# A change to a kernel

A Trainium2 kernel in raw Bass. Each change is traced through the code before it is run; then its result is given, and at the end why.

## The inputs

From the reference program:

~~~python
kernel_name = 'mk_flamingo_gated_d1_seqx_r4_56dd21'
~~~

The reference program's inputs, by name, type and shape:

~~~text
x: float32 [4, 512, 256]
ctx_768: float32 [4, 1601, 192]
g_xattn: float32 [1]
g_ffn: float32 [1]
L0_xattn_Wq: float32 [256, 256]
L0_xattn_bq: float32 [256]
L0_xattn_Wk: float32 [192, 256]
L0_xattn_bk: float32 [256]
L0_xattn_Wv: float32 [192, 256]
L0_xattn_bv: float32 [256]
L0_xattn_W1: float32 [256, 512]
L0_xattn_b1: float32 [512]
L0_xattn_W2: float32 [512, 256]
L0_xattn_b2: float32 [256]
L0_ffn_Wg_s: float32 [512, 256]
L0_ffn_Wu_s: float32 [512, 256]
L0_ffn_Wd_s: float32 [256, 512]
L0_ffn_Wg: float32 [8, 512, 256]
L0_ffn_Wu: float32 [8, 512, 256]
L0_ffn_Wd: float32 [8, 256, 512]
L0_ffn_Wr: float32 [8, 256]
L0_ffn_rb: float32 [8]
~~~

## The kernel

This version passes the check below. Parts that the changes do not touch are left out, as marked.

~~~python
from contextlib import ExitStack
import numpy as np
import concourse.bass as bass
from concourse import mybir
ALU = mybir.AluOpType
ACT = mybir.ActivationFunctionType
AX = mybir.AxisListType
F32 = mybir.dt.float32
F32R = mybir.dt.float32r
I32 = mybir.dt.int32
U32 = mybir.dt.uint32
P = 128
B, N, D = 4, 512, 256
M, C = 1601, 192
H, HD = 16, 16
F1 = 512
E = 8
DMA_RING = 4096
EPS = 1e-5
SCALE = HD ** -0.5
NT = N // P
TT = B * NT
MT = (M + P - 1) // P
MP = 1604
KCH = MP // 4
VJOBS = (MT + 1) // 2
SCH = 402
UNITS = B * H // 4
# ... lines 29 to 32 left out
NXB = 4
NYG = 4
EARLY = 10
GATHER_ORDER = list(range(EARLY, TT)) + list(range(EARLY))
LAST = slice(TT - NT, TT)
AT_LOGITS, AT_RANKS = 1, 2
STK = 3 * HD
# ... lines 40 to 46 stand in the diff
    if i < EARLY:
        return i
    return i - NBLK if i >= EARLY + NBLK else None
# ... lines 50 to 104 stand in the diff
            return whole.enter_context(nc.sbuf_tensor(name, shape, F32))
        x1 = kept("x1", [P, TT, D])
        stats, mv = kept("stats", [P, TT, 6]), kept("mv", [P, TT, 2])
# ... lines 108 to 113 left out
        cold = kept("cold", [P, 2 * MP])
        xn2 = parts[:, 0:TT * D].rearrange("p (t d) -> p t d", d=D)
        xn2T = parts[:, TT * D:2 * TT * D].rearrange("p (k n) -> p k n", k=2)
# ... lines 117 to 123 left out
def load_expert(sp, I, e, gu, down, done):
    for k in range(2):
        rows = slice(k * P, (k + 1) * P)
        sp.dma_start(gu[:, k, 0:F2], I["WgT"][e, rows, :]).then_inc(done, 16)
        sp.dma_start(gu[:, k, F2:2 * F2], I["WuT"][e, rows, :]).then_inc(done, 16)
    sp.dma_start(down, I["WdT"][e].rearrange("(k p) n -> p k n", p=P)).then_inc(done, 16)
def rstd_on_pool(nc, pool, tiles, mv, veps, rstd, power, ready, at, done, before):
    n = tiles.stop - tiles.start
    pool.wait_ge(ready, at)
    nc.gpsimd.tensor_scalar(veps[:, tiles], mv[:, tiles, 1], EPS, None, ALU.add).then_inc(done, 1)
    pool.wait_ge(done, before + 1)
    nc.gpsimd.tensor_tensor(rstd[:, tiles], veps[:, tiles], power[:, 0:n], ALU.pow).then_inc(done, 1)
# ... lines 136 to 170 stand in the diff
        kc = parts[:, 4 * N:4 * (N + MP)].rearrange("p (t c n) -> p t c n", t=2, c=2).bitcast(F32R)
        vp = sb("vp", [P, 2, MT, H, VW])
        kst = [sb(f"kst{i}", [P, 2, MP], F32R) for i in range(NKB)]
        qst = [sb(f"qst{i}", [P, 2, N], F32R) for i in range(NKB)]
        zeros = sb("zeros", [P, D])
        mpart = sb("mpart", [P, 4, NT, 4])
        mx = sb("mx", [P, 4, NT])
        mneg = sb("mneg", [16, P], F32R)
        probs = sb("probs", [P, NPB, 4, N])
        osb = sb("osb", [P, N])
        rden = sb("rden", [P, NT, 4])
        rspread = sb("rspread", [P, NT, 4, 32])
        on = sb("on", [P, 2, N])
        onc = sb("onc", [P, 2, N])
        h1 = sb("h1", [P, F1 // P, N])
        ytmp = sb("ytmp", [P, NT, D])
# ... lines 187 to 192 stand in the diff
        tanh_done = sem("tanh_done")
# ... lines 194 to 200 stand in the diff
        mx_ready = sem("mx_ready")
        st_full, exp_done, pv_done, pv_free = sem("st_full"), sem("exp_done"), sem("pv_done"), sem("pv_free")
        xn2_ready = sem("xn2_ready")
        ws_loaded = sem("ws_loaded")
# ... lines 205 to 211 stand in the diff
            def load_x(b):
                sp.dma_start(x1[:, b * NT:(b + 1) * NT, :],
# ... lines 214 to 237 stand in the diff
                    loaded = stack_loaded[u % NKB][p]
# ... lines 239 to 257 stand in the diff
            load_stacks(1)
            load_rows(0)
            load_ctx(1)
            for u in range(UNITS):
                b, hg = divmod(u, 4)
                if u + 2 < UNITS:
                    load_stacks(u + 2)
                if u > 0:
                    pack(u - 1)
                if u + 1 < UNITS:
                    load_rows(u + 1)
# ... lines 269 to 285 stand in the diff
                                    pattern=[[-32, 4]], channel_multiplier=1).then_inc(pool_ready, 1)
            nc.gpsimd.memset(zeros[:], 0.0)
            nc.gpsimd.memset(vp[:, :, :, :, HD:VW].rearrange("p c m h o -> p (c m h) o"), 1.0)
            for i in range(NKB):
                last = nc.gpsimd.memset(kst[i][:].bitcast(F32), 1.0)
            last.then_inc(pool_ready, 1)
# ... lines 292 to 296 left out
            for u in range(UNITS):
                if u % 4 == 1 and u // 4 + 2 < B:
                    make_rstd(u // 4 + 2)
# ... lines 300 to 317 stand in the diff
                             (b2[:], I["b2"].partition_broadcast(P)),
                             (gates[:, 0:1], I["g_xattn"].partition_broadcast(P)),
                             (gates[:, 1:2], I["g_ffn"].partition_broadcast(P)),
                             (wr[:], I["WrT"].rearrange("(k p) e -> p k e", p=P)),
                             (rb[:], I["rb"].partition_broadcast(P))):
                act.dma_start(dst, src).then_inc(w_loaded, 16)
            act.wait_ge(qk_loaded, 16 * QK_LOADS)
# ... lines 325 to 375 stand in the diff
                    pe.wait_ge(xn_ready, NT * (b + 1))
                    for t in range(NT):
# ... lines 378 to 384 stand in the diff
                elif kind == "K":
                    _, b, dt, q = job
                    pe.wait_ge(ctx_loaded, 64 * (b + 1))
                    for k, (w, c) in enumerate(((wk0, c0), (wk1, c1))):
                        last = nc.tensor.matmul(slot[:, 0:KCH], w[:, dt * P:(dt + 1) * P],
                                                c[:, q * KCH:(q + 1) * KCH], start=(k == 0), stop=(k == 1))
                elif kind == "V":
                    _, b, g = job
                    if (b, g) == (0, 0):
                        pe.wait_ge(w_loaded, 16 * W_LOADS)
                    for mt in range(2 * g, min(2 * g + 2, MT)):
                        w, i = key_rows(mt), mt % 2
# ... lines 397 to 410 stand in the diff
                elif kind == "SUM":
                    pe.wait_ge(pv_free, job[1] + 2)
                    for t in range(NT):
                        last = nc.tensor.matmul(slot[:, 4 * t:4 * t + 4], osb[:, t * P:(t + 1) * P],
                                                sel[:], start=True, stop=True)
                elif kind == "DIV":
# ... lines 417 to 421 left out
                elif kind == "XT2":
                    _, b, k = job
                    pe.wait_ge(xn2_ready, NT * (b + 1))
                    for t in range(NT):
                        last = nc.tensor.transpose(slot[:, t * P:(t + 1) * P],
# ... lines 427 to 433 stand in the diff
                            last = nc.tensor.matmul(slot[:, t * E:(t + 1) * E], xn2T[:, k, at:at + P],
                                                    wr[:, k, :], start=(k == 0), stop=(k == 1))
                elif kind == "W1":
                    _, b, f = job
                    for half in range(2):
                        pe.wait_ge(packed[half], 64 * 2 * (b + 1))
                    for k in range(2):
                        last = nc.tensor.matmul(slot, w1[:, k, f * P:(f + 1) * P], onc[:, k, :],
# ... lines 442 to 463 stand in the diff
                b, hg = divmod(u, 4)
# ... lines 465 to 496 stand in the diff
            parts = [0]
            def own(ins):
# ... lines 499 to 504 stand in the diff
                for i in range(b * NT, (b + 1) * NT):
                    last = nc.vector.bn_stats(stats[:, i, :], x1[:, i, :])
                own(last)
                for i in range(b * NT, (b + 1) * NT):
                    last = nc.vector.bn_aggr(mv[:, i, :], stats[:, i, :])
                last.then_inc(var_ready, 1)
            statistics(0)
# ... lines 512 to 517 stand in the diff
                                            ALU.subtract, ALU.mult).then_inc(xn_ready, 1)
            def second_norm():
# ... lines 520 to 527 left out
                for u in range(UNITS - NKB, UNITS):
                    for loaded in stack_loaded[u % NKB]:
                        dve.wait_ge(loaded, STACK_LOADS * (u // NKB + 1))
                dve.wait_ge(rstd_ready, 2 * B + 2)
# ... lines 532 to 629 stand in the diff
    with ExitStack() as ctx:
        def sb(name, shape, dt=F32):
            return ctx.enter_context(nc.sbuf_tensor(name, shape, dt))
        def sem(name):
            return ctx.enter_context(nc.semaphore(name))
# ... lines 635 to 665 left out
        w_e = [sem(f"w_e{e}") for e in range(E)]
        consts = sem("consts")
        ln = sem("ln")
        sq = sem("sq")
        xn2_ready, turned, xn2T_ready = sem("xn2_ready"), sem("turned"), sem("xn2T_ready")
        logits_full, logits_ready, exp_ready = sem("logits_full"), sem("logits_ready"), sem("exp_ready")
        owner_ready = sem("owner_ready")
        cnt_ready, rank_full, slots_ready = sem("cnt_ready"), sem("rank_full"), sem("slots_ready")
        step = sem("step")
        scattered = sem("scattered")
        gu_full, silu_done, h_ready = sem("gu_full"), sem("silu_done"), sem("h_ready")
        ht_full, ht_copied, y_full, y_out = sem("ht_full"), sem("ht_copied"), sem("y_full"), sem("y_out")
        t_full, xt_ready = sem("t_full"), sem("xt_ready")
        xb_loaded = [sem(f"xb_loaded{i}") for i in range(NXB)]
        y_stored = [sem(f"y_stored{i}") for i in range(NXB)]
        gathered = [sem(f"gathered{i}") for i in range(NYG)]
        combined, out_done = sem("combined"), sem("out_stored")
# ... lines 683 to 685 left out
        def _(sp):
            for e in range(E):
                load_expert(sp, I, e, wgu[:, e], wd[:, e], w_e[e])
            def load_block(r):
                if r >= NXB:
                    sp.wait_ge(t_full, r - NXB + 1)
                sp.dma_start(xb[:, r % NXB, :], xg_dram[r * P:(r + 1) * P, :]).then_inc(xb_loaded[r % NXB], 16)
            sp.wait_ge(scattered, 16 * 2 * TT)
            for r in range(NXB - 1):
                load_block(r)
            for r in range(NBLK):
                if r + NXB - 1 < NBLK:
                    load_block(r + NXB - 1)
                sp.wait_ge(y_out, EARLY + r + 1)
                sp.dma_start(yg_dram[r * P:(r + 1) * P, :], ysb[:, r % NXB, :]).then_inc(y_stored[r % NXB], 16)
            for n, t in enumerate(GATHER_ORDER[TT - EARLY:]):
                sp.wait_ge(combined, TT - EARLY + n + 1)
                sp.dma_start(O["out"][t // NT, (t % NT) * P:(t % NT + 1) * P, :], x1[:, t, :]).then_inc(out_done, 16)
            for n, t in enumerate(range(EARLY, TT)):
                sp.wait_ge(y_out, EARLY + NBLK + n + 1)
                sp.dma_start(O["out"][t // NT, (t % NT) * P:(t % NT + 1) * P, :], x1[:, t, :]).then_inc(out_done, 16)
            sp.wait_ge(out_done, 16 * TT)
        @block.gpsimd
        def _(pool):
# ... lines 710 to 732 left out
        def _(act):
# ... lines 734 to 738 left out
            def take_ht(i):
# ... lines 740 to 742 left out
                nc.scalar.activation(hT[:, i % 2].rearrange("p k n -> p (k n)"), ht_ps[:, i % 2, :],
                                     ACT.Copy).then_inc(ht_copied, 1)
            for i in range(JOBS + 1):
# ... lines 746 to 749 left out
                if i == AT_LOGITS:
                    act.wait_ge(logits_ready, 1)
                    nc.scalar.activation(prob[:], logit[:], ACT.Exp, scale=-1.0).then_inc(exp_ready, 1)
        @block.tensor
        def _(pe):
# ... lines 755 to 769 left out
            def ranks():
# ... lines 771 to 773 left out
                at, n = TT * E, TT * E
# ... lines 775 to 837 left out
        def _(dve):
# ... lines 839 to 883 left out
            def make_slots():
# ... lines 885 to 887 left out
                src, reach = 0, 1
                while reach < TT:
# ... lines 890 to 892 left out
                    src, reach = 1 - src, 2 * reach
# ... lines 894 to 922 left out
            def take_y(i):
# ... lines 924 to 930 left out
                if t is not None:
                    dst = acc[:, t, :]
                else:
                    dst = ysb[:, r % NXB, :]
# ... lines 935 to 950 left out
            for i in range(JOBS + 2):
# ... lines 952 to 961 left out
                if i >= late:
                    steps = TT - EARLY
# ... lines 964 to 967 left out
def score_at(q):
    return q * SCH if q < 3 else MP - SCH
# ... lines 970 to 1003 left out
~~~

## The check

Each version is built for the chip and then run in the instruction-level simulator with its race detector on. The run must end, and the outputs must be finite and agree with the reference within bounds. A version can fail by a data race, a semaphore race, a deadlock, NaN or inf, wrong values, a read of memory that it has not written, or a refusal by the build. The simulator fills memory that was never written with NaN and refuses most reads of bytes that still belong to an earlier tile. The race detector takes semaphore waits and drains, with what follows from them, as order. Queue order serves between TensorE's matmuls and transposes, except in the row-tile case below; on another engine it does not order a compute instruction's write after an earlier compute instruction's read, whatever the distance. It also counts as data races, when nothing orders them, two engines on one PSUM bank and 32-partition quadrant, reads included; two matmuls from different row tiles of one tiling mode into one bank and quadrant; and two Pool instructions in which different Q7 cores both read or both write the same 16 partitions, the cores being counted from each operand's start partition. A wait on an engine's compute instruction covers its earlier compute instructions. Most reads of SBUF or PSUM bytes last written under another tensor's name are refused, padding included.

## Change 1, to the kernel above

~~~diff
--- before.py
+++ after.py
@@ -40,7 +40,8 @@
 NKB = 3
 NPB = 2
 LEAD = 3
-NSLOT = 4
+NS = 3
+NW = 4
 NST = 3
 VW = HD + 1
 def tile_of(i):
@@ -50,55 +51,56 @@
 def key_rows(mt):
     return min(P, M - mt * P)
 def schedule():
-    def proj(b):
-        return ([("XT", b, dt) for dt in range(2)] + [("Q", b, dt) for dt in range(2)],
-                [("K", b, dt, q) for dt in range(2) for q in range(4)],
-                [("V", b, g) for g in range(VJOBS)])
     def scores(u):
-        return [("S", u, 2 * p + j, t, q) for p in range(2) for t in range(NT) for q in range(4) for j in range(2)]
-    qj, k, v = proj(0)
-    prologue = k + qj + v + scores(0) + [("MX", 0)]
-    jobs = [[] for _ in range(UNITS * MT)]
+        return [("S", u, p, t, q) for p in range(2) for t in range(NT) for q in range(4)]
+    def x_jobs(b):
+        return [("XT", b, dt) for dt in range(2)], [("Q", b, dt) for dt in range(2)]
+    def k_jobs(b):
+        return [("K", b, dt, q) for dt in range(2) for q in range(4)]
+    def v_jobs(b):
+        return [("V", b, g) for g in range(VJOBS)]
+    chunks = [[] for _ in range(UNITS * MT)]
+    early = scores(0)
     for u in range(1, UNITS):
-        chunks, start = scores(u), MT * (u - 1) - LEAD
-        for n, chunk in enumerate(chunks):
-            at = start + n * MT // len(chunks)
+        start = MT * (u - 1) - LEAD
+        for n, chunk in enumerate(scores(u)):
+            at = start + n * MT // len(scores(u))
             if at < 0:
-                prologue.append(chunk)
+                early.append(chunk)
             else:
-                jobs[at].append(chunk)
-        jobs[start + MT].append(("MX", u))
+                chunks[at].append(chunk)
+    others = [[] for _ in range(UNITS * MT)]
     for u in range(UNITS):
         b, hg = divmod(u, 4)
-        extra = {}
+        at = {mt: others[MT * u + mt] for mt in range(MT)}
         if u > 0:
-            extra[1], extra[2] = [("SUM", u - 1)], [("DIV", u - 1)]
+            at[2].append(("SUM", u - 1))
+            at[4].append(("DIV", u - 1))
+        if u + 1 < UNITS:
+            at[MT - LEAD].append(("MX", u + 1))
+        if hg == 0 and b > 0:
+            for f, mt in enumerate((7, 8, 9, 11)):
+                at[mt].append(("W1", b - 1, f))
+            at[12].append(("W2", b - 1, 0))
+        if hg == 1 and b > 0:
+            at[0].append(("W2", b - 1, 1))
+        if hg == 1 and b + 1 < B:
+            xt, q = x_jobs(b + 1)
+            for mt, job in zip((1, 3, 5, 6, 7, 8, 9, 11, 12), xt + q + k_jobs(b + 1)):
+                at[mt].append(job)
+        if hg == 2 and b + 1 < B:
+            for mt, job in zip((0, 1, 3, 5, 6, 7, 8, 9, 11, 12), k_jobs(b + 1)[5:] + v_jobs(b + 1)):
+                at[mt].append(job)
         if u == UNITS - 1:
             for n in range(B - 1):
-                extra[7 + 2 * n] = [("XT2", n, 0), ("XT2", n, 1)]
-                extra[8 + 2 * n] = [("LG", n)]
-        if hg == 0 and b > 0:
-            for f in range(F1 // P):
-                extra[5 + f] = [("W1", b - 1, f)]
-            extra[10], extra[11] = [("W2", b - 1, 0)], [("W2", b - 1, 1)]
-        if b + 1 < B:
-            qj, k, v = proj(b + 1)
-            if hg == 1:
-                extra[3], extra[5], extra[6] = qj[0:2], qj[2:3], qj[3:4]
-                for n in range(5):
-                    extra[8 + n] = k[n:n + 1]
-            if hg == 2:
-                extra[0] = k[5:6]
-                extra[1], extra[3] = extra[1] + k[6:7], k[7:8]
-                for n in range(VJOBS):
-                    extra[4 + n] = v[n:n + 1]
-        for mt, more in extra.items():
-            jobs[MT * u + mt] += more
-    steps = [(m // MT, m % MT, sorted(jobs[m], key=lambda job: job[0] != "S")) for m in range(UNITS * MT)]
+                for mt, job in zip((3 * n + 5, 3 * n + 6, 3 * n + 7), (("XT2", n, 0), ("XT2", n, 1), ("LG", n))):
+                    at[min(mt, MT - 1)].append(job)
+    xt, q = x_jobs(0)
+    first = k_jobs(0) + xt + q + v_jobs(0)
     b = B - 1
-    epilogue = ([("SUM", UNITS - 1), ("DIV", UNITS - 1)] + [("W1", b, f) for f in range(F1 // P)] +
-                [("W2", b, 0), ("W2", b, 1)])
-    return prologue, steps, epilogue
+    last = ([("SUM", UNITS - 1), ("DIV", UNITS - 1)] + [("W1", b, f) for f in range(F1 // P)] +
+            [("W2", b, 0), ("W2", b, 1)])
+    return first, early, [(m // MT, m % MT, chunks[m], others[m]) for m in range(UNITS * MT)], last
 def build(nc, I, O):
     with ExitStack() as whole:
         def kept(name, shape):
@@ -136,35 +138,45 @@
 def attention(nc, I, x1, stats, mv, veps, power, rstd, tg, ident, xg_dram,
               parts, cold, shared):
     xn2, xn2T, wgu_s, wd_s, wr, rb, logit = shared
-    prologue, steps, epilogue = schedule()
-    order = list(prologue)
-    for _, _, jobs in steps:
-        order += jobs
-    order += epilogue
-    slot_of = {job: n for n, job in enumerate(order)}
+    first, early, steps, last_jobs = schedule()
+    order = first + [("MX", 0)] + [job for _, _, _, jobs in steps for job in jobs] + last_jobs
+    place = {job: n for n, job in enumerate(order)}
+    inner = range(len(first) + 1, len(order) - len(last_jobs))
+    def bank(n):
+        return 0 if n in inner else n % NW
+    before_in_bank = {}
+    held = {}
+    for n in range(len(order)):
+        if bank(n) in held:
+            before_in_bank[n] = order[held[bank(n)]]
+        held[bank(n)] = n
+    by_act = [job for job in order if job[0] in ("XT", "V", "W1")]
+    by_dve = [job for job in order if job[0] not in ("XT", "V", "W1")]
     leading = [job for job in order if job[0] in ("Q", "K")]
-    def hi_count(job):
-        return leading.index(job) + 1
+    freed = {job: n + 1 for jobs in (by_act, by_dve) for n, job in enumerate(jobs)}
+    hi_count = {job: n + 1 for n, job in enumerate(leading)}
+    pairs = early + [pair for _, _, chunk, _ in steps for pair in chunk]
+    pair_at = {pair: n for n, pair in enumerate(pairs)}
     def count(job):
-        return slot_of[job] + 1
+        return place[job] + 1
     with ExitStack() as ctx:
         def sb(name, shape, dt=F32):
             return ctx.enter_context(nc.sbuf_tensor(name, shape, dt))
         def sem(name):
             return ctx.enter_context(nc.semaphore(name))
-        ring = ctx.enter_context(nc.psum_tensor("ring", [P, NSLOT, 512], F32))
-        st_ps = ctx.enter_context(nc.psum_tensor("st_ps", [P, NST, 512], F32))
+        s_ps = ctx.enter_context(nc.psum_tensor("s_ps", [P, NS, 512], F32))
+        work = ctx.enter_context(nc.psum_tensor("work", [P, NW, 512], F32))
         pv_ps = ctx.enter_context(nc.psum_tensor("pv_ps", [P, 512], F32))
         gates = sb("gates", [P, 2])
         sel = sb("sel", [P, 4])
         wq = sb("wq", [P, 2, D])
-        wk0, wk1 = sb("wk0", [P, D]), sb("wk1", [C - P, D])
-        wv0, wv1 = sb("wv0", [P, D]), sb("wv1", [C - P, D])
+        wk0, wk1 = sb("wk0", [P, D]), sb("wk1", [P, D])
+        wv0, wv1 = sb("wv0", [P, D]), sb("wv1", [P, D])
         bq, bk, b1 = sb("bq", [P, 2]), sb("bk", [P, 2]), sb("b1", [P, F1 // P])
-        bv, b2 = sb("bv", [P, D]), sb("b2", [P, D])
+        b2 = sb("b2", [P, D])
         w1 = sb("w1", [P, 2, F1])
         w2 = sb("w2", [P, F1 // P, D])
-        c0, c1 = cold[:, 0:MP], cold[0:C - P, MP:2 * MP]
+        c0, c1 = cold[:, 0:MP], cold[:, MP:2 * MP]
         xn = sb("xn", [P, NT, D])
         xnT = sb("xnT", [P, 2, N])
         qc = parts[:, 0:4 * N].rearrange("p (t c n) -> p t c n", t=2, c=2).bitcast(F32R)
@@ -187,6 +199,7 @@
         x_loaded, w_loaded = [sem(f"x_loaded{b}") for b in range(B)], sem("w_loaded")
         qk_loaded = sem("qk_loaded")
         ctx_loaded = sem("ctx_loaded")
+        padded = sem("padded")
         packed = [sem("packed0"), sem("packed1")]
         pool_ready = sem("pool_ready")
         var_ready, rstd_ready = sem("var_ready"), sem("rstd_ready")
@@ -194,7 +207,8 @@
         spread_ready = sem("spread_ready")
         hi_ready = sem("hi_ready")
         xn_ready = sem("xn_ready")
-        ring_full, ring_free = sem("ring_full"), sem("ring_free")
+        s_full, s_free = sem("s_full"), sem("s_free")
+        job_full, free_act, free_dve = sem("job_full"), sem("free_act"), sem("free_dve")
         dve_part = sem("dve_part")
         stack_loaded = [[sem(f"stack_loaded{i}_{p}") for p in range(2)] for i in range(NKB)]
         row_loaded = [sem(f"row_loaded{i}") for i in range(NKB)]
@@ -205,7 +219,7 @@
         x1_ready = sem("x1_ready")
         zeroed = sem("zeroed")
         QK_LOADS, W_LOADS = 5, 11
-        STACK_LOADS = 16 * 2 * 6
+        STACK_LOADS = 16 * 2 * 4
         block = ctx.enter_context(nc.Block())
         @block.sync
         def _(sp):
@@ -214,24 +228,24 @@
                              I["x"][b].rearrange("(t p) d -> p t d", p=P)).then_inc(x_loaded[b], 16)
             def load_ctx(b):
                 if b > 0:
-                    sp.wait_ge(ring_full, count(("V", b - 1, VJOBS - 1)))
+                    sp.wait_ge(job_full, count(("V", b - 1, VJOBS - 1)))
                 for dst, r0, r1 in ((c0, 0, P), (c1, P, C)):
-                    sp.dma_start(dst[:, 0:M], I["ctxT"][b, r0:r1, :]).then_inc(ctx_loaded, 16)
-                    sp.dma_start(dst[:, M:MP], I["ctxT"][b, r0:r1, 2 * M - MP:M]).then_inc(ctx_loaded, 16)
+                    sp.dma_start(dst[0:r1 - r0, 0:M], I["ctxT"][b, r0:r1, :]).then_inc(ctx_loaded, 16)
+                    sp.dma_start(dst[0:r1 - r0, M:MP], I["ctxT"][b, r0:r1, 2 * M - MP:M]).then_inc(ctx_loaded, 16)
             load_ctx(0)
             for b in range(B):
                 load_x(b)
             def pack(u):
-                sp.wait_ge(ring_free, count(("DIV", u)))
+                sp.wait_ge(free_dve, freed["DIV", u])
                 b, hg = divmod(u, 4)
                 if hg == 0 and b > 0:
-                    sp.wait_ge(ring_full, count(("W1", b - 1, F1 // P - 1)))
+                    sp.wait_ge(job_full, count(("W1", b - 1, F1 // P - 1)))
                 for h in range(4):
                     at = 64 * (hg % 2) + HD * h
                     sp.dma_start(onc[at:at + HD, hg // 2, :], on[32 * h:32 * h + HD, u % 2, :]).then_inc(packed[u % 2], 16)
             def load_stacks(u):
                 b, hg = divmod(u, 4)
-                sp.wait_ge(ring_free, max(count(("K", b, 1, 3)), count(("Q", b, 1))))
+                sp.wait_ge(free_dve, max(freed["K", b, 1, 3], freed["Q", b, 1]))
                 if u >= NKB:
                     sp.wait_ge(st_full, 4 * MT * (u - NKB + 1))
                 for p in range(2):
@@ -239,19 +253,22 @@
                     for j in range(2):
                         head = 4 * hg + 2 * p + j
                         dt, r = head // 8, HD * (head % 8)
-                        for g, (qpart, kpart) in enumerate(((0, 0), (0, 1), (1, 0))):
-                            at = 64 * j + HD * g
-                            sp.dma_start(kst[u % NKB][at:at + HD, p, :].bitcast(F32),
-                                         kc[r:r + HD, dt, kpart, :].bitcast(F32)).then_inc(loaded, 16)
-                            sp.dma_start(qst[u % NKB][at:at + HD, p, :].bitcast(F32),
-                                         qc[r:r + HD, dt, qpart, :].bitcast(F32)).then_inc(loaded, 16)
+                        both, third = slice(64 * j, 64 * j + 2 * HD), slice(64 * j + 2 * HD, 64 * j + STK)
+                        sp.dma_start(kst[u % NKB][both, p, :].bitcast(F32),
+                                     kc[r:r + HD, dt].bitcast(F32)).then_inc(loaded, 16)
+                        sp.dma_start(qst[u % NKB][both, p, :].bitcast(F32),
+                                     qc[r:r + HD, dt, 0:1, :].to_broadcast([HD, 2, N]).bitcast(F32)).then_inc(loaded, 16)
+                        sp.dma_start(kst[u % NKB][third, p, :].bitcast(F32),
+                                     kc[r:r + HD, dt, 0, :].bitcast(F32)).then_inc(loaded, 16)
+                        sp.dma_start(qst[u % NKB][third, p, :].bitcast(F32),
+                                     qc[r:r + HD, dt, 1, :].bitcast(F32)).then_inc(loaded, 16)
             def load_rows(u):
-                sp.wait_ge(ring_free, count(("MX", u)))
+                sp.wait_ge(free_dve, freed["MX", u])
                 for h in range(4):
                     at = 64 * (h % 2) + STK
                     sp.dma_start(qst[u % NKB][at:at + 1, h // 2, :].rearrange("o (t n) -> o t n", n=P).bitcast(F32),
                                  mneg[NT * h:NT * (h + 1), :].bitcast(F32)).then_inc(row_loaded[u % NKB], 16)
-            sp.wait_ge(pool_ready, 5)
+            sp.wait_ge(pool_ready, 6)
             sp.dma_start(xg_dram.rearrange("(j p) d -> p j d", p=P),
                          zeros[:, None, :].to_broadcast([P, NBLK, D])).then_inc(zeroed, 16)
             load_stacks(0)
@@ -269,17 +286,18 @@
                 if hg == 2 and b + 2 < B:
                     load_ctx(b + 2)
                 if u == UNITS - 2:
-                    sp.wait_ge(ring_full, count(("V", B - 1, VJOBS - 1)))
+                    sp.wait_ge(job_full, count(("V", B - 1, VJOBS - 1)))
                     load_expert(sp, I, E, wgu_s, wd_s, ws_loaded)
             pack(UNITS - 1)
             sp.wait_ge(zeroed, 16)
             sp.wait_ge(ws_loaded, 80)
         @block.gpsimd
         def _(pool):
+            nc.gpsimd.memset(c1[64:P, :], 1.0).then_inc(pool_ready, 1)
             nc.gpsimd.memset(power[:], -0.5)
             nc.gpsimd.memset(ident[:], 0.0).then_inc(pool_ready, 1)
             nc.gpsimd.memset(sel[:], 0.0).then_inc(pool_ready, 1)
-            pool.wait_ge(pool_ready, 2)
+            pool.wait_ge(pool_ready, 3)
             nc.gpsimd.affine_select(out=ident[:], in_=ident[:], compare_op=ALU.not_equal, fill=1.0, base=0,
                                     pattern=[[-1, P]], channel_multiplier=1).then_inc(pool_ready, 1)
             nc.gpsimd.affine_select(out=sel[:], in_=sel[:], compare_op=ALU.not_equal, fill=1.0, base=-HD,
@@ -300,18 +318,19 @@
                 if u == UNITS - 1:
                     rstd_on_pool(nc, pool, slice(0, TT - NT), mv, veps, rstd, power, var_ready, B + 1,
                                  rstd_ready, 2 * B)
-                pool.wait_ge(ring_free, count(("SUM", u)))
+                pool.wait_ge(free_dve, freed["SUM", u])
                 nc.gpsimd.tensor_copy(rspread[:], rden[:, :, :, None].to_broadcast([P, NT, 4, 32])
                                       ).then_inc(spread_ready, 1)
         @block.scalar
         def _(act):
-            for dst, src in ((wk0[:], I["Wk"][0:P, :]), (wk1[:], I["Wk"][P:C, :]),
+            for dst, src in ((wk0[:], I["Wk"][0:P, :]), (wk1[0:C - P, :], I["Wk"][P:C, :]),
                              (bk[:], I["bk"]),
                              (wq[:], I["Wq"].rearrange("(k p) n -> p k n", p=P)),
                              (bq[:], I["bq"])):
                 act.dma_start(dst, src).then_inc(qk_loaded, 16)
-            for dst, src in ((wv0[:], I["Wv"][0:P, :]), (wv1[:], I["Wv"][P:C, :]),
-                             (bv[:], I["bv"].partition_broadcast(P)),
+            act.wait_ge(padded, 2)
+            for dst, src in ((wv0[:], I["Wv"][0:P, :]), (wv1[0:C - P, :], I["Wv"][P:C, :]),
+                             (wv1[C - P:C - P + 1, :], I["bv"].partition_broadcast(1)),
                              (w1[:], I["W1"].rearrange("(k p) n -> p k n", p=P)),
                              (w2[:], I["W2"].rearrange("(k p) n -> p k n", p=P)),
                              (b1[:], I["b1"]),
@@ -325,51 +344,78 @@
             def take_pv(u):
                 act.wait_ge(pv_done, MT * (u + 1))
                 if u > 0:
-                    act.wait_ge(ring_free, count(("DIV", u - 1)))
+                    act.wait_ge(free_dve, freed["DIV", u - 1])
                 nc.scalar.activation(osb[:], pv_ps[:], ACT.Copy).then_inc(pv_free, 1)
-            def take_hi(job):
-                if job[0] not in ("Q", "K"):
-                    return
-                b = job[1]
-                dt = job[2]
-                if job[0] == "Q" and dt == 0 and b > 0:
-                    u = 4 * b - 1
-                    for loaded in stack_loaded[u % NKB]:
-                        act.wait_ge(loaded, STACK_LOADS * (u // NKB + 1))
-                act.wait_ge(ring_full, count(job))
-                slot = ring[:, slot_of[job] % NSLOT]
-                if job[0] == "Q":
-                    last = nc.scalar.activation(qc[:, dt, 0, :], slot, ACT.Identity, bias=bq[:, dt:dt + 1])
-                else:
-                    q = job[3]
-                    last = nc.scalar.activation(kc[:, dt, 0, q * KCH:(q + 1) * KCH], slot[:, 0:KCH], ACT.Identity,
-                                                bias=bk[:, dt:dt + 1])
-                last.then_inc(hi_ready, 1)
-            for job in prologue:
-                take_hi(job)
+            def take(job):
+                kind, b = job[0], job[1]
+                slot = work[:, bank(place[job])]
+                if kind == "Q":
+                    dt = job[2]
+                    if dt == 0 and b > 0:
+                        u = 4 * b - 1
+                        for loaded in stack_loaded[u % NKB]:
+                            act.wait_ge(loaded, STACK_LOADS * (u // NKB + 1))
+                    act.wait_ge(job_full, count(job))
+                    nc.scalar.activation(qc[:, dt, 0, :], slot, ACT.Identity, bias=bq[:, dt:dt + 1]
+                                         ).then_inc(hi_ready, 1)
+                elif kind == "K":
+                    _, b, dt, q = job
+                    act.wait_ge(job_full, count(job))
+                    nc.scalar.activation(kc[:, dt, 0, q * KCH:(q + 1) * KCH], slot[:, 0:KCH], ACT.Identity,
+                                         bias=bk[:, dt:dt + 1]).then_inc(hi_ready, 1)
+                elif kind == "XT":
+                    if b > 0:
+                        act.wait_ge(job_full, count(("Q", b - 1, 1)))
+                    act.wait_ge(job_full, count(job))
+                    nc.scalar.activation(xnT[:, job[2], :], slot, ACT.Copy).then_inc(free_act, 1)
+                elif kind == "V":
+                    _, b, g = job
+                    mts = min(2, MT - 2 * g)
+                    w = key_rows(2 * g + mts - 1)
+                    if b >= 2 and g == 0:
+                        act.wait_ge(pv_done, 4 * MT * (b - 1))
+                    act.wait_ge(job_full, count(job))
+                    nc.scalar.activation(vp[0:w, b % 2, 2 * g:2 * g + mts, :, 0:HD],
+                                         slot[0:w, 0:mts * D].rearrange("p (m h d) -> p m h d", h=H, d=HD), ACT.Copy
+                                         ).then_inc(free_act, 1)
+                elif kind == "W1":
+                    f = job[2]
+                    if b > 0:
+                        act.wait_ge(job_full, count(("W2", b - 1, 1)))
+                    act.wait_ge(job_full, count(job))
+                    nc.scalar.activation(h1[:, f, :], slot, ACT.Relu, bias=b1[:, f:f + 1]).then_inc(free_act, 1)
+            for job in first:
+                take(job)
             act.wait_ge(w_loaded, 16 * W_LOADS)
             nc.scalar.activation(tg[:], gates[:], ACT.Tanh).then_inc(tanh_done, 1)
-            for u in range(UNITS):
-                for mt in range(MT):
-                    w, m = key_rows(mt), MT * u + mt
-                    for h in range(4):
-                        act.wait_ge(st_full, 4 * m + h + 1)
-                        if h == 0 and m >= NPB:
-                            act.wait_ge(pv_done, m - NPB + 1)
-                        nc.scalar.activation(probs[0:w, m % NPB, h, :], st_ps[0:w, (4 * m + h) % NST, :], ACT.Exp,
-                                             scale=SCALE).then_inc(exp_done, 1)
-                    if mt == 0 and u > 0:
-                        take_pv(u - 1)
-                    for job in steps[m][2]:
-                        take_hi(job)
+            for u, mt, _, jobs in steps:
+                w, m = key_rows(mt), MT * u + mt
+                for h in range(4):
+                    act.wait_ge(st_full, 4 * m + h + 1)
+                    if h == 0 and m >= NPB:
+                        act.wait_ge(pv_done, m - NPB + 1)
+                    nc.scalar.activation(probs[0:w, m % NPB, h, :], work[0:w, 1 + (4 * m + h) % NST, :], ACT.Exp,
+                                         scale=SCALE).then_inc(exp_done, 1)
+                    if h == 1:
+                        for job in jobs:
+                            take(job)
+                if mt == 0 and u > 0:
+                    take_pv(u - 1)
             take_pv(UNITS - 1)
+            for job in last_jobs:
+                take(job)
         @block.tensor
         def _(pe):
+            def free_bank(job):
+                if job in by_act:
+                    pe.wait_ge(free_act, freed[job])
+                else:
+                    pe.wait_ge(free_dve, freed[job])
             def do(job):
-                n = slot_of[job]
-                slot = ring[:, n % NSLOT]
-                if n >= NSLOT:
-                    pe.wait_ge(ring_free, n - NSLOT + 1)
+                n = place[job]
+                slot = work[:, bank(n)]
+                if n in before_in_bank:
+                    free_bank(before_in_bank[n])
                 kind = job[0]
                 if kind == "XT":
                     _, b, dt = job
@@ -378,7 +424,7 @@
                         last = nc.tensor.transpose(slot[:, t * P:(t + 1) * P], xn[:, t, dt * P:(dt + 1) * P], ident[:])
                 elif kind == "Q":
                     _, b, dt = job
-                    pe.wait_ge(ring_free, count(("XT", b, 1)))
+                    pe.wait_ge(free_act, freed["XT", b, 1])
                     for k in range(2):
                         last = nc.tensor.matmul(slot, wq[:, k, dt * P:(dt + 1) * P], xnT[:, k, :],
                                                 start=(k == 0), stop=(k == 1))
@@ -397,14 +443,6 @@
                         for k, (c, wv) in enumerate(((c0, wv0), (c1, wv1))):
                             last = nc.tensor.matmul(slot[0:w, i * D:(i + 1) * D], c[:, mt * P:mt * P + w], wv[:, :],
                                                     start=(k == 0), stop=(k == 1))
-                elif kind == "S":
-                    _, u, h, t, q = job
-                    if h % 2 == 0 and (t, q) == (0, 0):
-                        pe.wait_ge(stack_loaded[u % NKB][h // 2], STACK_LOADS * (u // NKB + 1))
-                    at = 64 * (h % 2)
-                    last = nc.tensor.matmul(slot[:, 0:SCH], qst[u % NKB][at:at + STK, h // 2, t * P:(t + 1) * P],
-                                            kst[u % NKB][at:at + STK, h // 2, score_at(q):score_at(q) + SCH],
-                                            start=True, stop=True)
                 elif kind == "MX":
                     pe.wait_ge(mx_ready, job[1] + 1)
                     last = nc.tensor.transpose(slot[0:16, 0:P], mx[:].rearrange("p h t -> p (h t)"), ident[:])
@@ -427,7 +465,7 @@
                                                    xn2[:, b * NT + t, k * P:(k + 1) * P], ident[:])
                 elif kind == "LG":
                     b = job[1]
-                    pe.wait_ge(ring_free, count(("XT2", b, 1)))
+                    pe.wait_ge(free_dve, freed["XT2", b, 1])
                     for t in range(NT):
                         at = (b * NT + t) * P
                         for k in range(2):
@@ -442,22 +480,33 @@
                                                 start=(k == 0), stop=(k == 1))
                 elif kind == "W2":
                     _, b, half = job
-                    pe.wait_ge(ring_free, count(("W1", b, F1 // P - 1)))
+                    pe.wait_ge(free_act, freed["W1", b, F1 // P - 1])
                     for i in range(2):
                         t = 2 * half + i
                         for k in range(F1 // P):
                             last = nc.tensor.matmul(slot[:, i * D:(i + 1) * D], h1[:, k, t * P:(t + 1) * P],
                                                     w2[:, k, :], start=(k == 0), stop=(k == F1 // P - 1))
-                last.then_inc(ring_full, 1)
+                last.then_inc(job_full, 1)
+            def score(pair):
+                _, u, p, t, q = pair
+                if (t, q) == (0, 0):
+                    pe.wait_ge(stack_loaded[u % NKB][p], STACK_LOADS * (u // NKB + 1))
+                for j in range(2):
+                    n = 2 * pair_at[pair] + j
+                    rows = slice(64 * j, 64 * j + STK)
+                    if n >= NS:
+                        pe.wait_ge(s_free, n - NS + 1)
+                    nc.tensor.matmul(s_ps[:, n % NS, 0:SCH], qst[u % NKB][rows, p, t * P:(t + 1) * P],
+                                     kst[u % NKB][rows, p, score_at(q):score_at(q) + SCH],
+                                     start=True, stop=True).then_inc(s_full, 1)
             def st(u, mt, h):
                 w, idx = key_rows(mt), 4 * (MT * u + mt) + h
                 if mt == 0 and h == 0:
                     pe.wait_ge(row_loaded[u % NKB], 64 * (u // NKB + 1))
                 if idx >= NST:
                     pe.wait_ge(exp_done, idx - NST + 1)
-                at = 64 * (h % 2)
-                rows = slice(at, at + STK + 1)
-                nc.tensor.matmul(st_ps[0:w, idx % NST, :], kst[u % NKB][rows, h // 2, mt * P:mt * P + w],
+                rows = slice(64 * (h % 2), 64 * (h % 2) + STK + 1)
+                nc.tensor.matmul(work[0:w, 1 + idx % NST, :], kst[u % NKB][rows, h // 2, mt * P:mt * P + w],
                                  qst[u % NKB][rows, h // 2, :], start=True, stop=True).then_inc(st_full, 1)
             def pv(m):
                 u, mt = divmod(m, MT)
@@ -465,32 +514,39 @@
                 w = key_rows(mt)
                 pe.wait_ge(exp_done, 4 * (m + 1))
                 if mt == 0:
-                    pe.wait_ge(ring_free, count(("V", b, VJOBS - 1)))
+                    pe.wait_ge(free_act, freed["V", b, VJOBS - 1])
                     pe.wait_ge(pv_free, u + 1)
                 for h in range(4):
                     last = nc.tensor.matmul(pv_ps[32 * h:32 * h + VW, :], vp[0:w, b % 2, mt, 4 * hg + h, :],
                                             probs[0:w, m % NPB, h, :], start=(mt == 0), stop=(mt == MT - 1))
                 last.then_inc(pv_done, 1)
-            pe.wait_ge(pool_ready, 4)
+            pe.wait_ge(pool_ready, 5)
+            pe.wait_ge(padded, 2)
             pe.wait_ge(qk_loaded, 16 * QK_LOADS)
-            for job in prologue:
+            for job in first:
                 do(job)
-            for u, mt, jobs in steps:
-                chunks = [job for job in jobs if job[0] == "S"]
-                others = [job for job in jobs if job[0] != "S"]
-                for p in range(2):
-                    for job in chunks[2 * p:2 * p + 2]:
-                        do(job)
-                    for j in range(2):
-                        st(u, mt, 2 * p + j)
-                for job in chunks[4:]:
+            for pair in early[:2 * 16]:
+                score(pair)
+            do(("MX", 0))
+            for pair in early[2 * 16:]:
+                score(pair)
+            pe.wait_ge(free_dve, freed["MX", 0])
+            pe.wait_ge(free_act, freed["V", 0, VJOBS - 1])
+            for u, mt, chunk, jobs in steps:
+                for pair in chunk[0:1]:
+                    score(pair)
+                for h in range(2):
+                    st(u, mt, h)
+                for job in jobs:
                     do(job)
+                for pair in chunk[1:]:
+                    score(pair)
+                for h in range(2, 4):
+                    st(u, mt, h)
                 if MT * u + mt > 0:
                     pv(MT * u + mt - 1)
-                for job in others:
-                    do(job)
             pv(MT * UNITS - 1)
-            for job in epilogue:
+            for job in last_jobs:
                 do(job)
         @block.vector
         def _(dve):
@@ -499,6 +555,8 @@
                 parts[0] += 1
                 ins.then_inc(dve_part, 1)
                 dve.wait_ge(dve_part, parts[0])
+            nc.vector.memset(wk1[64:P, :], 0.0).then_inc(padded, 1)
+            nc.vector.memset(wv1[64:P, :], 0.0).then_inc(padded, 1)
             nc.vector.memset(pv_ps[:], 0.0).then_inc(pv_free, 1)
             def statistics(b):
                 dve.wait_ge(x_loaded[b], 16)
@@ -512,6 +570,8 @@
             dve.wait_ge(qk_loaded, 16 * QK_LOADS)
             def normalise(b):
                 dve.wait_ge(rstd_ready, 2 * b + 2)
+                if b > 0:
+                    dve.wait_ge(job_full, count(("XT", b - 1, 1)))
                 for t in range(NT):
                     i = b * NT + t
                     nc.vector.tensor_scalar(xn[:, t, :], x1[:, i, :], mv[:, i, 0:1], rstd[:, i:i + 1],
@@ -532,98 +592,95 @@
                 for t in tiles:
                     nc.vector.tensor_scalar(xn2[:, t, :], x1[:, t, :], mv[:, t, 0:1], rstd[:, t:t + 1],
                                             ALU.subtract, ALU.mult).then_inc(xn2_ready, 1)
+            def top_of(pair):
+                _, u, p, t, q = pair
+                if (p, t, q) == (0, 0, 0) and u >= 1:
+                    dve.wait_ge(mx_ready, u)
+                for j in range(2):
+                    n = 2 * pair_at[pair] + j
+                    dve.wait_ge(s_full, n + 1)
+                    nc.vector.tensor_reduce(mpart[:, 2 * p + j, t, q:q + 1], s_ps[:, n % NS, 0:SCH], AX.X, ALU.max
+                                            ).then_inc(s_free, 1)
+                if (p, t, q) == (1, NT - 1, 3):
+                    dve.wait_ge(s_free, n + 1)
+                    if u >= 1:
+                        dve.wait_ge(job_full, count(("MX", u - 1)))
+                    nc.vector.tensor_reduce(mx[:], mpart[:], AX.X, ALU.max).then_inc(mx_ready, 1)
             def do(job):
-                n = slot_of[job]
-                slot = ring[:, n % NSLOT]
+                slot = work[:, bank(place[job])]
                 kind = job[0]
-                if kind == "XT" and job[2] == 0:
-                    normalise(job[1])
-                    if job[1] + 1 < B:
-                        statistics(job[1] + 1)
-                dve.wait_ge(ring_full, n + 1)
-                if kind == "XT":
-                    nc.vector.tensor_copy(xnT[:, job[2], :], slot).then_inc(ring_free, 1)
-                elif kind == "LG":
+                if kind in ("XT", "V", "W1"):
+                    return
+                dve.wait_ge(job_full, count(job))
+                if kind == "LG":
                     at = job[1] * NT
                     nc.vector.tensor_tensor(logit[:, at:at + NT], slot[:, 0:NT * E].rearrange("p (t e) -> p t e", e=E),
                                             rb[:, None, :].to_broadcast([P, NT, E]), ALU.add
-                                            ).then_inc(ring_free, 1)
+                                            ).then_inc(free_dve, 1)
                 elif kind == "XT2":
                     _, b, k = job
-                    nc.vector.tensor_copy(xn2T[:, k, b * N:(b + 1) * N], slot).then_inc(ring_free, 1)
+                    nc.vector.tensor_copy(xn2T[:, k, b * N:(b + 1) * N], slot).then_inc(free_dve, 1)
                 elif kind == "Q":
                     _, b, dt = job
-                    dve.wait_ge(hi_ready, hi_count(job))
+                    dve.wait_ge(hi_ready, hi_count[job])
                     nc.vector.scalar_tensor_tensor(out=qc[:, dt, 1, :], in0=slot, scalar=bq[:, dt:dt + 1],
                                                    in1=qc[:, dt, 0, :].bitcast(F32), op0=ALU.add, op1=ALU.subtract
-                                                   ).then_inc(ring_free, 1)
+                                                   ).then_inc(free_dve, 1)
                 elif kind == "K":
                     _, b, dt, q = job
                     cols = slice(q * KCH, (q + 1) * KCH)
-                    dve.wait_ge(hi_ready, hi_count(job))
+                    dve.wait_ge(hi_ready, hi_count[job])
                     nc.vector.scalar_tensor_tensor(out=kc[:, dt, 1, cols], in0=slot[:, 0:KCH], scalar=bk[:, dt:dt + 1],
                                                    in1=kc[:, dt, 0, cols].bitcast(F32), op0=ALU.add, op1=ALU.subtract
-                                                   ).then_inc(ring_free, 1)
-                elif kind == "V":
-                    _, b, g = job
-                    mts = min(2, MT - 2 * g)
-                    w = key_rows(2 * g + mts - 1)
-                    if (b, g) == (0, 0):
-                        dve.wait_ge(w_loaded, 16 * W_LOADS)
-                    if b >= 2 and g == 0:
-                        dve.wait_ge(pv_done, 4 * MT * (b - 1))
-                    for i in range(mts):
-                        last = nc.vector.tensor_tensor(
-                            vp[0:w, b % 2, 2 * g + i, :, 0:HD],
-                            slot[0:w, i * D:(i + 1) * D].rearrange("p (h d) -> p h d", d=HD),
-                            bv[0:w].rearrange("p (h d) -> p h d", d=HD), ALU.add)
-                    last.then_inc(ring_free, 1)
-                elif kind == "S":
-                    _, u, h, t, q = job
-                    if (h, t, q) == (0, 0, 0) and u >= 1:
-                        dve.wait_ge(mx_ready, u)
-                    last = nc.vector.tensor_reduce(mpart[:, h, t, q:q + 1], slot[:, 0:SCH], AX.X, ALU.max)
-                    last.then_inc(ring_free, 1)
-                    if (h, t, q) == (3, NT - 1, 3):
-                        dve.wait_ge(ring_free, n + 1)
-                        nc.vector.tensor_reduce(mx[:], mpart[:], AX.X, ALU.max).then_inc(mx_ready, 1)
+                                                   ).then_inc(free_dve, 1)
                 elif kind == "MX":
                     u = job[1]
                     if u >= 1:
                         dve.wait_ge(row_loaded[(u - 1) % NKB], 64 * ((u - 1) // NKB + 1))
-                    nc.vector.tensor_scalar(mneg[:], slot[0:16, 0:P], -1.0, None, ALU.mult).then_inc(ring_free, 1)
+                    nc.vector.tensor_scalar(mneg[:], slot[0:16, 0:P], -1.0, None, ALU.mult).then_inc(free_dve, 1)
                 elif kind == "SUM":
-                    nc.vector.reciprocal(rden[:].rearrange("p t h -> p (t h)"), slot[:, 0:16]).then_inc(ring_free, 1)
+                    nc.vector.reciprocal(rden[:].rearrange("p t h -> p (t h)"), slot[:, 0:16]).then_inc(free_dve, 1)
                 elif kind == "DIV":
                     u = job[1]
                     if u >= 2:
                         dve.wait_ge(packed[u % 2], 64 * (u // 2))
-                    nc.vector.tensor_tensor(on[:, u % 2, :], osb[:], slot, ALU.mult).then_inc(ring_free, 1)
-                elif kind == "W1":
-                    f = job[2]
-                    nc.vector.tensor_scalar(h1[:, f, :], slot, b1[:, f:f + 1], 0.0, ALU.add, ALU.max
-                                            ).then_inc(ring_free, 1)
+                    nc.vector.tensor_tensor(on[:, u % 2, :], osb[:], slot, ALU.mult).then_inc(free_dve, 1)
                 elif kind == "W2":
                     _, b, half = job
                     for i in range(2):
                         last = nc.vector.tensor_tensor(ytmp[:, 2 * half + i, :], slot[:, i * D:(i + 1) * D], b2[:],
                                                        ALU.add)
-                    last.then_inc(ring_free, 1)
-                    dve.wait_ge(ring_free, n + 1)
+                    last.then_inc(free_dve, 1)
+                    dve.wait_ge(free_dve, freed[job])
                     dve.wait_ge(tanh_done, 1)
                     for t in range(2 * half, 2 * half + 2):
                         i = b * NT + t
                         nc.vector.scalar_tensor_tensor(out=x1[:, i, :], in0=ytmp[:, t, :], scalar=tg[:, 0:1],
                                                        in1=x1[:, i, :], op0=ALU.mult, op1=ALU.add
                                                        ).then_inc(x1_ready, 1)
-            for job in prologue:
+            for job in first:
+                if job == ("XT", 0, 0):
+                    normalise(0)
+                    statistics(1)
                 do(job)
-            for u, mt, jobs in steps:
+            for pair in early[:2 * 16]:
+                top_of(pair)
+            do(("MX", 0))
+            for pair in early[2 * 16:]:
+                top_of(pair)
+            for u, mt, chunk, jobs in steps:
+                b, hg = divmod(u, 4)
+                for pair in chunk:
+                    top_of(pair)
                 for job in jobs:
                     do(job)
+                if hg == 1 and mt == 0 and b + 1 < B:
+                    normalise(b + 1)
+                    if b + 2 < B:
+                        statistics(b + 2)
                 if u == UNITS - 1 and mt == 2:
                     second_norm()
-            for job in epilogue:
+            for job in last_jobs:
                 do(job)
 def experts(nc, I, O, x1, stats, mv, veps, power, rstd, tg, ident, xg_dram, yg_dram, shared):
     xn2, xn2T, wgu_s, wd_s, wr, rb, logit = shared
~~~

### Trace

1. The hunks, in order:
- Constants: `NSLOT` becomes `NS = 3`, `NW = 4`.
- `schedule`: returns `first`, `early`, steps (score pairs, other jobs), `last`.
- `attention` head: `bank(n)`, `before_in_bank`, `freed`; PSUM `s_ps`, `work`; `wk1`, `wv1`, `c1` grow to 128 partitions; `bv` removed.
- Semaphores `padded`, `s_full`, `s_free`, `job_full`, `free_act`, `free_dve`; `STACK_LOADS` 128.
- SP: ctx loads sliced, waits renamed, four stack DMAs per head, `pool_ready` 6.
- Pool: new `memset(c1[64:P, :], 1.0)`, wait 3.
- ACT: `bv` into `wv1` row 64; `take` evacuates XT, V, W1; exp reads `work` banks 1 to 3.
- PE: `free_bank`, `score`, new step order.
- DVE: two padding memsets, `top_of`, `normalise` moved, V and W1 blocks removed.

2. PSUM: 3 + 4 + 1 = 8 banks, which fits exactly.

3. `pool_ready` counts: `c1` 1, `ident` 2, `sel` 3, selects 4 and 5, `kst` 6. Pool waits 3, PE 5, SP 6, and all agree. PE's read of `c1` rows 64 to 127 follows `pe.wait_ge(pool_ready, 5)`. The ctx DMA writes only rows 0 to 63.

4. Pool neighbours of the new memset:
`nc.gpsimd.memset(c1[64:P, :], 1.0).then_inc(pool_ready, 1)`, then `memset(power[:], -0.5)`, `memset(ident[:], 0.0)`, `memset(sel[:], 0.0)`, and only then `pool.wait_ge(pool_ready, 3)`.
Counted from the start partition, as the check counts, the first memset has core 0 on partitions 64 to 79, core 1 on 80 to 95, core 2 on 96 to 111, core 3 on 112 to 127. `sel` is `[P, 4]` from partition 0, so cores 4 to 7 write those same groups.
Does anything order the two? The increment on the `c1` memset is first waited for after the `sel` memset has been issued. The Trainium skill, "GPSIMD Engine Reference", states that consecutive Pool instructions are no barrier between Q7 cores: a core starts the next instruction once its own share is done.
So different cores write the same 16 partitions in two unordered Pool instructions. The check's rule speaks of partitions, not bytes, so the distinct tensors do not excuse the pair. This is a data race among the first Pool instructions, on every schedule.

5. Padding values. DVE zeroes `wk1[64:P]` and `wv1[64:P]`, bringing `padded` to 2. The `bv` DMA into `wv1[64:65]` stands behind `act.wait_ge(padded, 2)`. The `wk1[0:64]` DMA touches other partitions. K gains 1 × 0; V gains 1 × `bv` from row 64 and zeros above. The W loads still number 11.

6. Stack DMAs. Per `p`: 2 heads × 4 DMAs × 16 = 128 = `STACK_LOADS`. Source `kc[r:r + HD, dt]` is [16, 2, MP] and the destination is [32, MP]. In flat order row 2i holds k-hi and row 2i+1 k-lo, against q-hi in both; `third` pairs k-hi with q-lo. The same three products result. Whether the builder accepts the unequal shapes, the Trainium skill does not say; the verdict does not rest on it.

7. Banks of `work`. `first` has 8 + 2 + 2 + 7 = 19 jobs, n = 0 to 18; `("MX", 0)` is n = 19, bank 3; `inner` starts at 20, all in bank 0.
The first `st` writes bank 1. Last holders are V at n = 17 (bank 1), V at n = 18 (bank 2) and MX (bank 3). They are freed by `pe.wait_ge(free_act, freed["V", 0, VJOBS - 1])` and `pe.wait_ge(free_dve, freed["MX", 0])`.
At the end, `pv(MT * UNITS - 1)` waits `exp_done` 832, so every exp read precedes the last jobs in banks 1 to 3. For Q and K, ACT reads the slot, DVE waits `hi_ready`, and `free_dve` then covers both readers.

8. `s_ps`. n = 0, 1, 2 use banks 0, 1, 2. n = 3 (row tile 64) reuses bank 0 of n = 0 (row tile 0) after `s_free >= 1`, which follows `s_full >= 1`. The two row tiles of one pair always land in different banks. The last, n = 1023, waits `s_free` 1021.

9. Can PE and DVE lock? PE runs `jobs` before `chunk[1:]`, while DVE runs all chunks before `jobs`. Two jobs in a step with several chunks, the first of them freed by DVE, would lock on bank 0.
- hg 0 (b > 0): mt 2, 4, 7, 8, 9, 10, 11, 12, one job each.
- hg 1 and hg 2: at most one job at each mt from 0 to 12.
- u = 15: mt 12 holds `("XT2", 2, 1)` and `("LG", 2)`, but `scores(15)` ends at 179 + 403 // 32 = 191, which is u = 14, mt 9. No chunk stands there.
MX of u + 1 at mt 10 follows its last pair at mt 9, so `mx_ready` arrives. No cycle here.

10. Other waits. SUM at mt 2 needs `take_pv(u - 1)`, done after mt 0, whose `pv_done` comes at the end of PE's mt 0. `load_stacks(4)` needs `("K", 1, 1, 3)`, at u = 2, mt 3; the first pair of unit 4 is at step 36, u = 2, mt 10. W1 at mt 7 needs `pack(u - 1)`, released by DIV at mt 4. XT at mt 1 needs `normalise`, run by DVE after mt 0; `statistics(b + 2)` follows and feeds Pool's `make_rstd`. The body of `make_rstd` is left out. All printed waits can be met.

11. Orders to keep, some of them formerly given by the single ring:
- `xn`: `job_full` of `("XT", b - 1, 1)`.
- `xnT`: `job_full` of `("Q", b - 1, 1)`.
- `h1`: `job_full` of `("W2", b - 1, 1)`.
- `mx`: `job_full` of `("MX", u - 1)`; `mpart`: `mx_ready >= u`.
- `vp`: `pv_done >= 4 * MT * (b - 1)`, now on ACT.
- `qc`, `kc`: ACT's `stack_loaded` wait at Q, mt 5, before K at mt 7; DVE inherits it through `hi_ready`.
The removed DVE wait on `w_loaded` is carried over: PE waits for it at `("V", 0, 0)`, and DVE reads `b2` and `rb` only after later `job_full` counts.

12. V evacuation: g = 0 reads 128 rows × 512 columns, both halves written; g = 6 has `mts` = 1, w = 1601 − 1536 = 65, columns 0 to 255, exactly what the matmul wrote. ACT reads PSUM and writes SBUF, which is legal. The first part of `second_norm` is left out.

13. Weighing. Banks, counts and the schedule close on printed lines. The certain fault is step 4: the offset Pool memset of `c1[64:P]` and the full-height memsets after it have no wait between them, and they open the Pool stream. A refusal of the reshaped DMA of step 6 would come earlier, but nothing printed shows one. The forecast is failure by a data race on Pool.

Verdict before the run: it fails with a data race (chance of passing: 20 in 100).

### Result

The version failed with a data race.

~~~text
RaceCondition: Serialization hazard (Pool instruction with Q7 core 0 writing SBUF partitions 64-79 then Pool instruction with Q7 core 4 writing SBUF partitions 64-79): the earlier instruction is Pool instruction #5 and engine Pool is only synchronized with Pool instructions through #4 when the current instruction issues; two Q7 cores both reading, or both writing, the same 16 SBUF partitions at the same time can corrupt data and hang the Pool engine (seen on trn2 hardware). Make the Pool engine wait for the earlier instruction's completion before it issues the current one.
Earlier instruction:
I-535 :  PL Memset out=[dt.float32@cold_set+206916:[[3208, 64], [1, 1604]]] mode=Const constant=1065353216  update:S[pool_ready]++1
Current instruction:
I-536 :  PL Memset out=[dt.float32@power_set:[[16, 128], [1, 16]]] mode=Const constant=3204448256 
~~~

## Trying a fix

Step 4 found this fault: instruction #5 is `memset(c1[64:P, :], 1.0)` (I-535), with core 0 on partitions 64-79; I-536 is `memset(power[:], -0.5)`, with core 4 there. The repair is a Pool wait on the first before the second issues.

~~~diff
--- before.py
+++ after.py
@@ -295,4 +295,5 @@
         def _(pool):
             nc.gpsimd.memset(c1[64:P, :], 1.0).then_inc(pool_ready, 1)
+            pool.wait_ge(pool_ready, 1)
             nc.gpsimd.memset(power[:], -0.5)
             nc.gpsimd.memset(ident[:], 0.0).then_inc(pool_ready, 1)
~~~

At the new wait only the `c1` memset can have raised `pool_ready`, so count 1 proves it complete before any full-height Pool memset issues. No increment is added, so the waits for 3, 5 and 6 keep their meaning, and the wait depends on no other engine. The bank, count and schedule steps held on a recount. The remaining risk is a second fault later in the long rewrite, in the reshaped stack DMAs or beside a left-out line. Chance of passing: 83 in 100.

The patched version passed the check.

The run confirms the cure in the simulator, though the patched version was not run on a chip. The new wait puts a real completion between the two memsets and leaves the fill of `c1`, the counts and the rest of the change as they were. It gives up the overlap of that fill with the Pool instructions that follow it.

## Why change 1 failed

The deciding rule comes from the check and the message: cores are counted from the operand's start partition, and two different cores may not both write, or both read, the same 16 partitions in two unordered Pool instructions, even in different tensors.

The `power` memset also stands in the version before the change. There the printed Pool writes around it all start at partition 0, so each group meets the same core.

This kernel was not run on a chip. The message reports corruption and hangs seen on trn2.

The trace in hindsight. The forecast was right, and step 4 decided it by the real cause. It worked the pair through `sel`, whereas the message names the nearer neighbour `power`, which the step listed but whose allocation the printed code leaves out.

Step 10 could not read the body of `make_rstd`, nor step 12 the first part of `second_norm`; both said so. The doubt of step 6 is settled for the build and the simulator: the patched version keeps the reshaped DMAs and passes. No run showed a second fault.

To carry over. When a change adds a Pool instruction, or moves the start partition of one of its operands, map Q7 cores to 16-partition groups from each operand's start. Where a different core writes the same 16 partitions in another Pool instruction, or where both instructions read them, look for a wait that orders the two, whatever the tensors. Where each group meets the same core in both, this rule asks for no wait.
